# A change to a kernel

A Trainium2 kernel in raw Bass. Each change is traced through the code before it is run; then its result is given, and at the end why.

## The inputs

From the reference program:

~~~python
kernel_name = 'mk_xattn_ffn_d1_seqx_r8_ae4e09'
~~~

The reference program's inputs, by name, type and shape:

~~~text
x: float32 [8, 128, 128]
ctx_1024: float32 [8, 128, 128]
L0_xattn_wq: float32 [128, 128]
L0_xattn_bq: float32 [128]
L0_xattn_wk: float32 [128, 128]
L0_xattn_bk: float32 [128]
L0_xattn_wv: float32 [128, 128]
L0_xattn_bv: float32 [128]
L0_xattn_wo: float32 [128, 128]
L0_xattn_bo: float32 [128]
L0_ffn_norm_scale: float32 [128]
L0_ffn_gate_w: float32 [32, 128]
L0_ffn_gate_b: float32 [32]
L0_ffn_w1: float32 [32, 256, 128]
L0_ffn_b1: float32 [32, 256]
L0_ffn_w2: float32 [32, 128, 128]
L0_ffn_b2: float32 [32, 128]
~~~

## The kernel

This version passes the check below. Parts that the changes do not touch are left out, as marked.

~~~python
from contextlib import ExitStack
import numpy as np
import concourse.bass as bass
from concourse import mybir
F32 = mybir.dt.float32
BF16 = mybir.dt.bfloat16
I32 = mybir.dt.int32
U32 = mybir.dt.uint32
ALU = mybir.AluOpType
ACT = mybir.ActivationFunctionType
AX = mybir.AxisListType
P = 128
B = 8
D = 128
H = 16
DK = D // H
G = 4
HP = H // 2
E = 32
K = 4
FF = 128
TOK = B * P
C = 64
UNITS = 64
TILES = 48
PAIRS = TILES // 2
FIRST = E
SINGLES = E // 2
DOUBLE = UNITS - TILES
WB = 8
PE_ROWS = (1, 3, 5, 7)
U = 4
ITEMS = [(0,), (1,)] + [(2 * q, 2 * q + 1) for q in range(1, PAIRS)]
START = 3
BEFORE = [sum(map(len, ITEMS[:i])) for i in range(len(ITEMS) + 1)]
PARTS = ((0, 1), (1, 4), (4, 8))
ROW = D + 4
LIMIT = 7.0
ROUND = 3.0 * 2.0 ** 22
ALPHA = 1.702
EPS = 1e-5
C_ID, C_TRI, C_IOTA, C_BASE, C_CODE, C_P, C_DUMMY = 0, 128, 256, 288, 320, 352, 353
C_PAIR = C_DUMMY + TILES
C_NEXT, C_HALF, C_PART, C_MASK = C_PAIR + 1, C_PAIR + 2, C_PAIR + 3, C_PAIR + 4
C_BQ, C_BK, C_BV, C_END = C_MASK + 4, C_MASK + 8, C_MASK + 9, C_MASK + 11
C_BQF = C_MASK + 10
GH = H // G
SLOTS = 3
SUMMED = B - 3
def sent_back(i):
    return 16 * sum(len(ITEMS[j]) for j in range(i % U, i + 1, U))
def fetched(q):
    return 32 * (q // U + 1) - (16 if q % U == 0 else 0)
# ... lines 54 to 74 left out
def blank_rows():
    r = np.zeros((C, E, ROW), np.float32)
    r[:, :, D] = K * TOK + C * np.arange(E)[None, :] + np.arange(C)[:, None]
    return r
def build(nc, x, ctxT, wqkvT, woT, bo, scale, gateT, gate_b, w12T, b12, blank, consts, out):
    ctx = ExitStack()
    def sb(name, shape, dt=F32):
        return ctx.enter_context(nc.sbuf_tensor(name, shape, dt))
    def sem(name):
        return ctx.enter_context(nc.semaphore(name))
    with ctx:
        routed = nc.dram_tensor("routed", (E * TOK, ROW), F32, kind="Internal").ap()
        returned = nc.dram_tensor("returned", (K * TOK + C * E + TILES * P, D), F32, kind="Internal").ap()
# ... lines 88 to 98 left out
        cst = sb("cst", [P, C_END])
# ... lines 100 to 107 left out
        sel = sb("sel", [P, GH, P], BF16)
        id_bf = sb("id_bf", [P, P], BF16)
# ... lines 110 to 113 left out
        ident = cst[:, C_ID:C_ID + P]
# ... lines 115 to 125 left out
        mx = sb("mx", [P, G, 32], BF16)
        mx_words = mx[:, :, :].bitcast(F32)
        mx_parts = mx[:, :, :].rearrange("p g (c two) -> p g c two", two=2)
        mT_sb = sb("mT_sb", [P, P], BF16)
        pT = sb("pT", [P, 2, 2, HP // 2, P])
# ... lines 131 to 168 left out
        plan = sb("plan", [UNITS, 4])
        ecol = sb("ecol", [UNITS, 1])
        e_hot = sb("e_hot", [UNITS, E])
        junk = sb("junk", [UNITS, 2, E])
        base_i = sb("base_i", [UNITS, 1])
        cnt_i = sb("cnt_i", [UNITS, 1])
        a_i = sb("a_i", [UNITS, 1])
        m_i = sb("m_i", [UNITS, 1])
        r0_i = sb("r0_i", [UNITS, 1])
        diag = sb("diag", [UNITS, 4, UNITS])
        tab = sb("tab", [1, 2, UNITS], I32)
        inv = sb("inv", [P, 3, TILES])
        aside = sb("aside", [P, TILES])
        xt = sb("xt", [P, TILES, ROW])
        xtT = sb("xtT", [P, 2, 2, P])
        glu = sb("glu", [P, 2, 2, FF])
        lin = sb("lin", [P, 2, 2, FF])
        sg = sb("sg", [P, 2, 2, FF])
        gs = sb("gs", [P, 2, 2, FF])
        hid = sb("hid", [P, 2, 2, FF])
        hidT = sb("hidT", [P, 2, 2, P])
        dest_all = sb("dest_all", [P, TILES], U32)
        fin = w12_sb[:, :, :].rearrange("p e c -> p (e c)")[:, 0:B * K * D].rearrange("p (b k d) -> p b k d", b=B, k=K)
        acc = y_all
        y_slots = [pT[:, i // 2, 1, 2 * (i % 2):2 * (i % 2) + 2, :] for i in range(U)]
        scores = [ctx.enter_context(nc.psum_tensor(f"scores{i}", [P, 1024], F32)) for i in range(2)]
        bank = [scores[0][:, 0:512], scores[0][:, 512:1024], scores[1][:, 0:512], scores[1][:, 512:1024]]
        bank += [ctx.enter_context(nc.psum_tensor(f"bank{i}", [P, 512], F32))[:, :] for i in range(4, 8)]
        mT_ps = [bank[4][:, 0:P], bank[6][:, 0:P]]
        v_ps = bank[7][:, 0:2 * D].rearrange("p (r d) -> p r d", r=2)
        onT_ps = bank[6][:, P:2 * P]
        wo_ps = bank[5][:, P:P + D]
        tT_ps = bank[5][:, 2 * P:3 * P]
        g_ps = bank[5][:, 3 * P:3 * P + E]
        rank_ps = bank[6][:, 2 * P:2 * P + E]
        bo_ps = bank[5][:, 0:P]
        tT_late = bank[1][:, 0:P]
        g_late = bank[0][:, 0:E]
        cst_ld = sem("cst_ld")
        qa_mm = sem("qa_mm")
        qb_mm = sem("qb_mm")
        kT_mm = sem("kT_mm")
        v_mm = sem("v_mm")
        qa_done = sem("qa_done")
        qb_done = sem("qb_done")
        kT_done = sem("kT_done")
        max_done = [sem("max_done0"), sem("max_done1")]
        split_done = [sem("split_done0"), sem("split_done1")]
        bo_mm = sem("bo_mm")
        bo_done = sem("bo_done")
        mT_mm = [sem("mT_mm0"), sem("mT_mm1")]
        mT_done = [sem("mT_done0"), sem("mT_done1")]
        rows_done = sem("rows_done")
        wqkv_ld = sem("wqkv_ld")
        ln_ld = sem("ln_ld")
        wo_ld = sem("wo_ld")
        ffw_ld = sem("ffw_ld")
        bias_ld = sem("bias_ld")
        filled = sem("filled")
        const_set = sem("const_set")
        pool_set = sem("pool_set")
        st1_done = sem("st1_done")
# ... lines 231 to 254 left out
        onT_mm = sem("onT_mm")
        onT_done = sem("onT_done")
        wo_mm = sem("wo_mm")
        x2_done = sem("x2_done")
# ... lines 259 to 319 left out
        def counts_of(e):
            return m_bf[:, max(e - SUMMED, 0), :]
        def table(engine, kind, row, start, count, top):
            _, vals = nc.values_load_multi_w_load_instructions(
                tab[0:1, row, bass.ds(start, count)], engines=(kind,), min_val=0, max_val=top,
                skip_runtime_bounds_check_because="the plan clamps the expert to E-1 and the row to the expert's")
            return list(vals)
        def load_starts(engine, j):
            starts = routed.rearrange("(e r) c -> r e c", e=E)[0:C]
            if j >= 2:
                engine.wait_ge(xs_ld[j % 2], 16 * (j // 2))
            engine.dma_start(xt[C:P, 4 * j:4 * j + 4, :], starts[:, 4 * j:4 * j + 4, :]).then_inc(xs_ld[j % 2], 16)
        def load_kept(engine, b):
            src = returned[0:K * TOK, :].rearrange("(b p k) d -> b p k d", k=K, p=P)
            engine.dma_start(fin[:, b, :, :], src[b]).then_inc(fin_ld[b], 16)
        def store_out(engine, b):
            engine.wait_ge(acc_done[b], K)
            engine.dma_start(out[b * P:(b + 1) * P, :], acc[:, b, :]).then_inc(out_st, 16)
        def weighted_sum(engine, bs):
            engine.wait_ge(w_done, 1)
            engine.wait_ge(xr_done, B)
            for k in range(K):
                for b in bs:
                    if k:
                        engine.wait_ge(acc_done[b], k)
                    else:
                        engine.wait_ge(fin_ld[b], 16)
                    engine.scalar_tensor_tensor(out=acc[:, b, :], in0=fin[:, b, k, :], scalar=w_all[:, b, k:k + 1],
                                                in1=acc[:, b, :] if k else xr[:, b, :],
                                                op0=ALU.mult, op1=ALU.add).then_inc(acc_done[b], 1)
        @block.sync
        def _(sp):
# ... lines 352 to 402 left out
        def _(pool):
            pool.memset(half_neg[:, :], -0.5).then_inc(pool_set, 1)
            pool.memset(v_ext[:, :, :, :], 0.0).then_inc(pool_set, 1)
            pool.memset(mx[:, :, :], 0.0).then_inc(pool_set, 1)
            pool.memset(rows[:, :, :, D:ROW], 0.0).then_inc(pool_set, 1)
            pool.memset(bias_tab[:, :], 0.0).then_inc(btab_set, 1)
# ... lines 409 to 411 left out
            def root_one(i):
                lo, hi = PARTS[i]
                pool.wait_ge(ve1_done, i + 1)
                pool.tensor_tensor(rs1[:, lo:hi], ve1[:, lo:hi], half_neg[:, 0:hi - lo], ALU.pow).then_inc(rs1_done, 1)
            def add_bo(lo, hi):
                pool.wait_ge(bo_done, 1)
                for b in range(lo, hi):
                    pool.tensor_tensor(xbo[:, b, :], x_sb[:, b, :], bo_full[:, :], ALU.add).then_inc(xbo_done, 1)
            root_one(0)
            root_one(1)
            pool.wait_ge(cst_ld, 16)
            pool.tensor_scalar(m_sum[:, :], cst[:, C_BASE:C_BASE + E], 1.0 / P, None, ALU.mult).then_inc(msum_done, 1)
            pool.tensor_scalar(less_base[:, :], cst[:, C_BASE:C_BASE + E], -1.0 / P, None, ALU.mult).then_inc(msum_done, 1)
            pool.tensor_scalar(oh_first[:, :], cst[:, C_IOTA:C_IOTA + E], cst[:, C_PART:C_PART + 1], None,
                               ALU.is_equal).then_inc(btab_set, 1)
            for i in range(3):
                pool.wait_ge(x_ld[i], 16)
# ... lines 429 to 436 left out
            def split_again():
                pool.wait_ge(s_mm[0], 4)
                pool.wait_ge(btab_part, 2)
                pool.wait_ge(bres_done, 1)
                pool.tensor_tensor(b_res[0:E, 1, :], b_res[0:E, 0, :], bias_tab[0:E, :], ALU.subtract).then_inc(bres_done, 1)
            def scatter(r, ks):
                pool.wait_ge(rows_done, r + 1)
                pool.wait_ge(pos_done, r + 1)
                pool.wait_ge(filled, 16)
                pool.sem_inc(pool_turn, 1)
                for k in ks:
                    pool.indirect_dma_start(
                        out=routed, out_offset=bass.IndirectOffsetOnAxis(ap=pos[:, r % SLOTS, k:k + 1], axis=0),
                        in_=rows[:, r % SLOTS, k, :], in_offset=None).then_inc(sent[r % SLOTS], 16)
            def root(c):
                if c >= 1:
                    pool.wait_ge(rows_done, c)
                    pool.wait_ge(g_done, c)
                if c < B - 2:
                    pool.wait_ge(mv2_done, c + 1)
                    pool.tensor_scalar(ve2[:, :], mv2[:, 1:2], 1.0 + EPS, EPS * EPS, ALU.mult,
                                       ALU.add).then_inc(ve2_done, 1)
                pool.wait_ge(ve2_done, c + 1)
                pool.tensor_tensor(rs2[:, :], ve2[:, :], half_neg[:, 0:1], ALU.pow).then_inc(rs2_done, 1)
            def write_codes(r):
                if r >= SLOTS:
                    pool.wait_ge(sent[r % SLOTS], 16 * K * (r // SLOTS))
                pool.sem_inc(pool_turn, 1)
                pool.tensor_copy(rows[:, r % SLOTS, :, D], cst[:, C_CODE + K * r:C_CODE + K * (r + 1)]).then_inc(code_set, 1)
            def add_counts(r):
                pool.wait_ge(rank_mm, r + 1)
                pool.tensor_tensor(m_sum[:, :], m_sum[:, :], counts_of(r), ALU.add).then_inc(msum_done, 1)
                pool.wait_ge(code_set, r + 1)
# ... lines 470 to 502 left out
        def _(act):
            act.dma_start(wqkv_sb[:, :], wqkvT).then_inc(wqkv_ld, 16)
            act.dma_start(cst[:, :], consts).then_inc(cst_ld, 16)
            ctx_rows = ctxT.rearrange("i (b t) -> i b t", b=B)
            act.dma_start(cT_all[:, 1:4, :], ctx_rows[:, 1:4]).then_inc(c_ld[1], 16)
            act.dma_start(bo_sb[:, :], bo.to_broadcast([P, D])).then_inc(ln_ld, 16)
            act.dma_start(sc_sb[:, :], scale.to_broadcast([P, D])).then_inc(ln_ld, 16)
            act.dma_start(gb_sb[:, :], gate_b.to_broadcast([P, E])).then_inc(ln_ld, 16)
            def copy(dst, src):
                return act.activation(dst, src, ACT.Copy)
            def by_row(src):
                return src.rearrange("p (b s) -> p b s", s=P)
            def take_y(i, src):
                lo, hi = PARTS[i]
                act.wait_ge(yT_mm, i + 1)
                copy(yT_all[:, lo:hi, :], by_row(src)).then_inc(yT_done, 1)
            def take_q(src):
                act.wait_ge(qa_mm, 1)
                for j in range(GH // 2):
                    act.activation(qm[:, 4:8, j, :], by_row(src), ACT.Identity, bias=cst[:, C_BQ + j:C_BQ + j + 1],
                                   scale=cst[:, C_MASK + j:C_MASK + j + 1]).then_inc(qa_done, 1)
            def take_k(i, src):
                lo, hi = PARTS[i]
                act.wait_ge(kT_mm, i + 1)
                act.activation(kT_sb[:, lo:hi, :], by_row(src), ACT.Identity,
                               bias=cst[:, C_BK:C_BK + 1]).then_inc(kT_done, 1)
            def take_v(r):
                act.wait_ge(v_mm, max(r + 1, 2))
                copy(v_ext[:, r % 2, :, 0:DK], v_ps[:, r % 2, :].rearrange("p (h d) -> p h d", h=H)).then_inc(v_done, 1)
            def round_bias(i):
                n = (3 - i) * E
                if i == 0:
                    act.wait_ge(bias_ld, 16)
                    act.wait_ge(btab_set, 1)
                else:
                    act.wait_ge(bres_done, i)
                src = b_res[0:n, i - 1, :] if i else b_sb[:, :]
                copy(bias_tab[0:n, :], src).then_inc(btab_part, 1)
            def exp_half(half, r):
                act.wait_ge(st_mm[half], r + 1)
                act.activation(pT[:, half, :, :, :], scores[half][:, :].rearrange("p (j i s) -> p j i s", j=2, i=HP // 2),
                               ACT.Exp, scale=float(DK) ** -0.5).then_inc(exp_done[half], 1)
            take_y(0, bank[0][:, 0:P])
            act.wait_ge(cst_ld, 16)
            take_k(0, bank[4][:, 0:P])
            def take_x2(c):
                act.wait_ge(tmp_done, c + 1)
                copy(x2[:, c, :], wo_ps).then_inc(x2_done, 1)
            def write_rows(c):
                if c >= SLOTS:
                    act.wait_ge(sent[c % SLOTS], 16 * K * (c // SLOTS))
                act.wait_ge(rs2_done, c + 1)
                act.activation(rows[:, c % SLOTS, :, 0:D], tmp[:, None, :].to_broadcast([P, K, D]), ACT.Copy,
                               scale=rs2[:, 0:1]).then_inc(rows_done, 1)
            def take_on(c):
                act.wait_ge(onT_mm, c + 1)
                copy(onT[:, :], onT_ps).then_inc(onT_done, 1)
            def take_o(b):
                act.wait_ge(pv_mm, b + 1)
                copy(oT[:, :, :], bank[7]).then_inc(oT_done, 1)
            def take_t(c, src):
                act.wait_ge(tT_mm, c + 1)
                copy(tT[:, :], src).then_inc(tT_done, 1)
            for s in range(B):
# ... lines 567 to 571 left out
                if b >= 0:
                    exp_half(1, b)
                act.wait_ge(mT_mm[0], a + 1)
                copy(mT_sb[0:64, :], mT_ps[0][0:64, :]).then_inc(mT_done[0], 1)
                if s == 0:
                    take_k(1, bank[6][:, P:4 * P])
# ... lines 578 to 588 left out
                if c >= 1:
                    take_t(c, tT_ps)
                act.wait_ge(mT_mm[1], a + 1)
                copy(mT_sb[64:128, :], mT_ps[1][64:128, :]).then_inc(mT_done[1], 1)
                if s == 0:
                    take_k(2, bank[7])
# ... lines 595 to 622 left out
            def take_rows(i):
                act.wait_ge(xtT_mm, i + 1)
                n = len(ITEMS[i])
                copy(xtT[:, i % 2, 0:n, :], bank[4 + i % 2][:, 0:n * P].rearrange("p (h s) -> p h s", h=n)).then_inc(xtT_done, 1)
# ... lines 627 to 647 left out
            def fetch(u):
                if u % 4 == 0:
                    second.extend(table(act, mybir.EngineType.Activation, 0, TILES + u, 4, E - 1))
                act.dma_start(wb[:, u // 2, u % 2, :], w12T[:, bass.ds(second[u], 1), :]).then_inc(wb_ld[u // 4], 16)
            def spread_weights(j):
                if j == 0:
                    act.wait_ge(w_done, 1)
                for m in (2 * j, 2 * j + 1):
                    r, k = m // K, m % K
                    act.activation(diag_w[:, r, k, :], ident, ACT.Copy,
                                   scale=w_all[:, PE_ROWS[r], k:k + 1]).then_inc(diag_w_done, 1)
# ... lines 659 to 677 left out
        def _(pe):
            def busy(k, b=7):
                for _ in range(k):
                    pe.matmul(bank[b], ones_bf[:, :], ones_bf[:, None, :].to_broadcast([P, 4, P]), start=True, stop=True)
            pe.wait_ge(const_set, 1)
            busy(9)
            def turn_y(i, dst):
                lo, hi = PARTS[i]
                pe.wait_ge(y_done, hi)
                for b in range(lo, hi):
                    ins = pe.transpose(dst[:, (b - lo) * P:(b - lo + 1) * P], y_all[:, b, :], ident)
                ins.then_inc(yT_mm, 1)
            def project_k(i, dst):
                lo, hi = PARTS[i]
                pe.wait_ge(c_ld[i], 16)
                pe.matmul(dst, wqkv_sb[:, D:2 * D], cT_all[:, lo:hi, :], start=True, stop=True).then_inc(kT_mm, 1)
            def project_q(i, dst):
                lo, hi = PARTS[i]
                pe.wait_ge(yT_done, i + 1)
                return pe.matmul(dst, wqkv_sb[:, 0:D], yT_all[:, lo:hi, :], start=True, stop=True)
            def project_v(r):
                pe.matmul(v_ps[:, r % 2, :], cT_all[:, r, :], wqkv_sb[:, 2 * D:3 * D], start=True, stop=True).then_inc(v_mm, 1)
            def group(g):
                return slice(32 * g, 32 * g + 32)
            def plain(g, r, j):
                return pe.matmul(bank[g][:, j * P:(j + 1) * P], qm[group(g), r, j, :], kT_sb[group(g), r, :],
                                 start=True, stop=True)
            def shift(g, j):
                pe.matmul(bank[g][:, j * P:(j + 1) * P], sel[group(g), j, :], mT_sb[group(g), :], start=True, stop=False)
            def shifted(g, r, j):
                return pe.matmul(bank[g][:, j * P:(j + 1) * P], kT_sb[group(g), r, :], qm[group(g), r, j, :],
                                 start=False, stop=True)
            def scores_block(half, row_plain, row_shifted):
                mine, other = (2 * half, 2 * half + 1), (2 - 2 * half, 3 - 2 * half)
                def shifts(j):
                    if row_shifted is not None:
                        for g in other:
                            shift(g, j)
                def products(j):
                    if row_shifted is not None:
                        for g in other:
                            ins = shifted(g, row_shifted, j)
                        if j == GH - 1:
                            ins.then_inc(st_mm[1 - half], 1)
                def plains(j):
                    if row_plain is not None:
                        for g in mine:
                            ins = plain(g, row_plain, j)
                        if j == GH - 1:
                            ins.then_inc(s_mm[half], 1)
                shifts(0)
                products(0)
                shifts(1)
                plains(0)
                plains(1)
                products(1)
                plains(2)
                shifts(2)
                plains(3)
                products(2)
                shifts(3)
                products(3)
            def weigh_values(half, par):
                for g in range(2):
                    for j in range(GH):
                        ins = pe.matmul(bank[7][32 * j:32 * j + 32, (2 * half + g) * P:(2 * half + g + 1) * P],
                                        v_ext[:, par, GH * (2 * half + g) + j, :], pT[:, half, g, j, :], start=True, stop=True)
                return ins
            def turn_max(half, r):
                pe.wait_ge(split_done[half], r + 1)
                pe.matmul(mT_ps[half][64 * half:64 * half + 64, :], mx[:, 2 * half:2 * half + 2, :], id_bf[:, :],
                          start=True, stop=True).then_inc(mT_mm[half], 1)
            def turn_on(c):
                pe.wait_ge(on_done, c + 1)
                pe.transpose(onT_ps, on[:, :], ident).then_inc(onT_mm, 1)
            def project_o(c):
                pe.wait_ge(xbo_done, c + 1)
                pe.matmul(wo_ps, ident, xbo[:, c, :], start=True, stop=False)
                pe.wait_ge(onT_done, c + 1)
                pe.matmul(wo_ps, onT[:, :], wo_sb[:, :], start=False, stop=True).then_inc(wo_mm, 1)
            def rank(e):
                pe.wait_ge(m_done, e + 1)
                pe.wait_ge(msum_done, min(e, SUMMED) + 2)
                pe.matmul(rank_ps, tri_bf[:, :], counts_of(e), start=True, stop=False)
                for late in range(SUMMED, e):
                    pe.matmul(rank_ps, ones_bf[:, :], counts_of(late), start=False, stop=False)
                pe.matmul(rank_ps, ones_bf[:, :], m_sum[:, :], start=False, stop=True).then_inc(rank_mm, 1)
            def turn_o(b):
                pe.wait_ge(oT_done, b + 1)
                for g in range(G):
                    ins = pe.transpose(bank[4][:, g * P:(g + 1) * P], oT[:, g, :], ident)
                ins.then_inc(o_mm, 1)
            def turn_t(c, dst):
                pe.wait_ge(tmp_done, c + 1)
                pe.transpose(dst, tmp[:, :], ident).then_inc(tT_mm, 1)
            def gate(c, dst):
                pe.wait_ge(tT_done, c + 1)
                pe.matmul(dst, tT[:, :], gate_sb[:, :], start=True, stop=True).then_inc(gate_mm, 1)
            pe.wait_ge(wqkv_ld, 16)
            project_k(0, bank[4][:, 0:P])
            pe.wait_ge(cst_ld, 16)
            turn_y(0, bank[0])
            busy(1)
            project_q(0, bank[2][:, 0:P]).then_inc(qb_mm, 1)
            busy(2)
            for s in range(B):
                a, b, c, e = s, s - 1, s - 2, s - 3
                if s == 0:
                    pe.wait_ge(kT_done, 1)
                    pe.wait_ge(qb_done, 1)
                if s == 1:
                    pe.wait_ge(kT_done, 2)
                    pe.wait_ge(qb_done, 4)
                if s == 4:
                    pe.wait_ge(qa_done, 2)
                    pe.wait_ge(qb_done, 8)
                if b >= 0:
                    pe.wait_ge(exp_done[0], b + 1)
                    pe.wait_ge(mT_done[1], b + 1)
                scores_block(0, a, b if b >= 0 else None)
                if s == 0:
                    scores_block(1, 0, None)
                    turn_y(1, bank[5])
                    project_k(1, bank[6][:, P:4 * P])
                    project_v(0)
                    project_v(1)
                    pe.wait_ge(const_set, 4)
                    turn_max(0, 0)
                    project_q(1, bank[5][:, 0:3 * P]).then_inc(qb_mm, 1)
                if s == 1:
                    pe.wait_ge(const_set, 5)
                    pe.wait_ge(wo_ld, 32)
                    pe.matmul(bo_ps, cst[:, C_BV:C_BV + 1].to_broadcast([P, P]), wo_sb[:, :],
                              start=True, stop=True).then_inc(bo_mm, 1)
                    pe.wait_ge(kT_done, 3)
                if c >= 0:
                    turn_on(c)
                if b >= 0:
                    if b >= 1:
                        pe.wait_ge(oT_done, b)
                    pe.wait_ge(v_done, b + 2 if b + 2 < B else B)
                    weigh_values(0, b % 2)
                if c >= 0:
                    if c >= 1:
                        pe.wait_ge(g_done, c)
                        project_o(c)
                if s >= 1:
                    turn_max(0, a)
                if b >= 0:
                    pe.wait_ge(exp_done[1], b + 1)
                    weigh_values(1, b % 2).then_inc(pv_mm, 1)
                if e >= 0:
                    rank(e)
                pe.wait_ge(mT_done[0], a + 1)
                scores_block(1, a if s else None, a)
                if s == 0:
                    pe.wait_ge(kT_done, 2)
                    turn_max(1, 0)
                    pe.wait_ge(v_done, 2)
                    project_k(2, bank[7])
                else:
                    if s == 1:
                        pe.wait_ge(bo_done, 1)
                        turn_y(2, bank[5])
                    if c == 0:
                        pe.wait_ge(qa_done, 2)
                        pe.wait_ge(qb_done, 8)
                        project_o(0)
                    turn_o(b)
                    if a < B - 1:
                        project_v(a + 1)
                    if c >= 1:
                        pe.wait_ge(x2_done, c + 1)
                        turn_t(c, tT_ps)
                    if e >= 0:
                        pe.wait_ge(plhot_done, e + 1)
                    turn_max(1, a)
                    if s == 1:
                        project_q(2, bank[5]).then_inc(qa_mm, 1)
                    if c == 0:
                        pe.wait_ge(x2_done, 1)
                        turn_t(c, tT_ps)
                    if c >= 0:
                        gate(c, g_ps)
            pe.wait_ge(exp_done[0], B)
            pe.wait_ge(mT_done[1], B)
            turn_on(B - 2)
            scores_block(0, None, B - 1)
            pe.wait_ge(onT_done, B - 1)
            rank(B - 3)
            pe.wait_ge(g_done, B - 2)
            project_o(B - 2)
            pe.wait_ge(oT_done, B - 1)
            weigh_values(0, (B - 1) % 2)
            pe.wait_ge(exp_done[1], B)
            weigh_values(1, (B - 1) % 2).then_inc(pv_mm, 1)
            turn_t(B - 2, tT_late)
            busy(1, 3)
            turn_o(B - 1)
            gate(B - 2, g_late)
            busy(2, 3)
            pe.wait_ge(plhot_done, B - 2)
            turn_on(B - 1)
            pe.wait_ge(x2_done, B - 1)
            busy(2, 3)
            project_o(B - 1)
            rank(B - 2)
            busy(3, 3)
            turn_t(B - 1, tT_late)
            busy(2, 3)
            pe.wait_ge(g_done, B - 1)
            gate(B - 1, g_late)
            busy(5, 3)
            pe.wait_ge(plhot_done, B - 1)
            rank(B - 1)
            pe.matmul(bank[7][0:UNITS, 0:E], ones_bf[:, 0:UNITS], m_sum[:, :], start=True, stop=False)
            for late in range(SUMMED, B):
                pe.matmul(bank[7][0:UNITS, 0:E], ones_bf[:, 0:UNITS], counts_of(late), start=False, stop=False)
            pe.matmul(bank[7][0:UNITS, 0:E], ones_bf[:, 0:UNITS], less_base[:, :], start=False, stop=True).then_inc(cnt_mm, 1)
            pe.wait_ge(plan_step, 2)
            busy(9)
            pe.wait_ge(diag_done, 1)
            pe.wait_ge(plhot_done, B)
            pe.matmul(bank[6][:, 0:4 * UNITS], ones_f[0:UNITS, :], diag[:, :, :], start=True, stop=True).then_inc(plan_mm, 1)
            def turn_rows(i):
                q = ITEMS[i][0] // 2
                if i == 0:
                    pe.wait_ge(first_ld, 16)
                else:
                    pe.wait_ge(xa_ld[q % U], fetched(q))
                if q >= SINGLES:
                    pe.wait_ge(xb_ld[(q - SINGLES) % 2], 32 * ((q - SINGLES) // 2 + 1))
                else:
                    pe.wait_ge(xs_ld[q // 2 % 2], 16 * (q // 4 + 1))
                for h, t in enumerate(ITEMS[i]):
                    ins = pe.transpose(bank[4 + i % 2][:, h * P:(h + 1) * P], xt[:, t, 0:D], ident)
                ins.then_inc(xtT_mm, 1)
            def bias(dst, t, cols):
                q, h = t // 2, t % 2
                u = TILES + 2 * (q - SINGLES) + h
                hot_b = oh_unit[:, u:u + 1] if q >= SINGLES else oh_first[:, t:t + 1]
                pe.matmul(dst[0:C, :], oh_unit[:, t:t + 1].to_broadcast([P, C]), bias_tab[:, cols], start=True, stop=False)
                pe.matmul(dst[C:P, :], hot_b.to_broadcast([P, C]), bias_tab[:, cols], start=True, stop=False)
            def product(dst, t, src, cols):
                q, h = t // 2, t % 2
                w_b = wb[:, q - SINGLES, h, cols] if q >= SINGLES else w12_sb[:, t, cols]
                pe.matmul(dst[0:C, :], src[:, 0:C], w12_sb[:, bass.ds(first_of[t], 1), cols], start=False, stop=True)
                return pe.matmul(dst[C:P, :], src[:, C:P], w_b, start=False, stop=True)
            def pstep(i):
                par = i % 2
# ... lines 928 to 945 left out
                if i >= 1:
# ... lines 947 to 955 left out
                    for h in range(len(ITEMS[i - 1])):
                        pe.transpose(bank[6 + h][:, 0:P], hid[:, 1 - par, h, :], ident).then_inc(hidT_mm, 1)
                    if START <= i < len(ITEMS) - 1:
                        pe.wait_ge(xtT_done, i)
                        turn_rows(i + 1)
                    for h, t in enumerate(ITEMS[i - 1]):
                        if h:
                            bias(sums[h], t, slice(2 * FF, 2 * FF + D))
                        pe.wait_ge(hidT_done, BEFORE[i - 1] + h + 1)
                        ins = product(sums[h], t, hidT[:, 1 - par, h, :], slice(2 * FF, 2 * FF + D))
                    ins.then_inc(y_mm, 1)
            pe.wait_ge(ffw_ld, 16 * B)
# ... lines 968 to 986 left out
            for i, b in enumerate(PE_ROWS):
                pe.matmul(bank[i][:, 0:D], ident, xr[:, b, :], start=True, stop=False)
            busy(24)
            for i, b in enumerate(PE_ROWS):
                pe.wait_ge(fin_ld[b], 16)
                for k in range(K):
                    ins = pe.matmul(bank[i][:, 0:D], diag_w[:, i, k, :], fin[:, b, k, :], start=False, stop=k == K - 1)
                ins.then_inc(weighed_mm, 1)
        @block.vector
        def _(dve):
            dve.memset(ones_bf[:, :], 1.0).then_inc(const_set, 1)
            dve.memset(ones_f[:, :], 1.0).then_inc(const_set, 1)
            def stats(lo, hi):
                for b in range(lo, hi):
                    dve.bn_stats(st1[:, b, :], x_sb[:, b, :]).then_inc(st1_done, 1)
            def variance(lo, hi):
                for b in range(lo, hi):
                    dve.wait_ge(st1_done, b + 1)
                    dve.bn_aggr(mv1[:, b, :], st1[:, b, :]).then_inc(mv1_done, 1)
                dve.wait_ge(mv1_done, hi)
                dve.tensor_scalar(ve1[:, lo:hi], mv1[:, lo:hi, 1], EPS, None, ALU.add).then_inc(ve1_done, 1)
            def normalise(i):
                dve.wait_ge(rs1_done, i + 1)
                for b in range(*PARTS[i]):
                    dve.tensor_scalar(y_all[:, b, :], x_sb[:, b, :], mv1[:, b, 0:1], rs1[:, b:b + 1],
                                      ALU.subtract, ALU.mult).then_inc(y_done, 1)
            def take_q(r, src, js):
                shape = [P, js.stop - js.start, P]
                dve.scalar_tensor_tensor(out=qm[:, r, js, :], in0=src[:, None, :].to_broadcast(shape),
                                         scalar=cst[:, C_BQF:C_BQF + 1],
                                         in1=cst[:, C_MASK + js.start:C_MASK + js.stop, None].to_broadcast(shape),
                                         op0=ALU.add, op1=ALU.mult).then_inc(qb_done, 1)
            dve.wait_ge(x_ld[0], 16)
            stats(0, 1)
            variance(0, 1)
            normalise(0)
            dve.wait_ge(x_ld[1], 16)
            stats(1, 4)
            variance(1, 4)
            dve.wait_ge(cst_ld, 16)
            dve.wait_ge(qb_mm, 1)
            take_q(0, bank[2][:, 0:P], slice(0, GH))
            normalise(1)
            dve.tensor_copy(id_bf[:, :], ident).then_inc(const_set, 1)
            dve.tensor_scalar(sel[:, :, :], cst[:, C_IOTA:C_IOTA + GH, None].to_broadcast([P, GH, P]),
                              cst[:, C_PAIR:C_PAIR + 1], -1.0, ALU.is_equal, ALU.mult).then_inc(const_set, 1)
            def row_max(half, r):
                mine = slice(2 * half, 2 * half + 2)
                dve.wait_ge(s_mm[half], r + 1)
                if r >= 1:
                    dve.wait_ge(mT_mm[half], r)
                dve.tensor_reduce(mx_words[:, mine, 0:GH], scores[half][:, :].rearrange("p (g j t) -> p g j t", g=2, j=GH),
                                  AX.X, ALU.max).then_inc(max_done[half], 1)
                dve.wait_ge(max_done[half], r + 1)
                dve.tensor_tensor(mx_parts[:, mine, 0:GH, 0], mx_words[:, mine, 0:GH], mx_parts[:, mine, 0:GH, 1],
                                  ALU.subtract).then_inc(split_done[half], 1)
            def row_counts(e):
                dve.wait_ge(hot_done, e + 1)
                if e <= SUMMED:
                    dve.wait_ge(msum_done, e + 2)
                with nc.allow_low_precision(reason="sums of at most four zeros and ones are exact"):
                    dve.tensor_reduce(counts_of(e), hot[:, :, :].rearrange("p k e -> p e k"), AX.X,
                                      ALU.add).then_inc(m_done, 1)
            def row_stats(c):
                dve.wait_ge(wo_mm, c + 1)
                dve.bn_stats(st2[:, :], wo_ps).then_inc(st2_done, 1)
                dve.wait_ge(st2_done, c + 1)
                if c >= 1:
                    dve.wait_ge(ve2_done, c)
                dve.bn_aggr(mv2[:, :], st2[:, :]).then_inc(mv2_done, 1)
                if c >= B - 2:
                    dve.wait_ge(mv2_done, c + 1)
                    dve.wait_ge(rs2_done, c)
                    dve.tensor_scalar(ve2[:, :], mv2[:, 1:2], 1.0 + EPS, EPS * EPS, ALU.mult, ALU.add).then_inc(ve2_done, 1)
            def row_scaled(c):
                dve.wait_ge(mv2_done, c + 1)
                if c >= 1:
                    dve.wait_ge(tT_mm, c)
                    dve.wait_ge(rows_done, c)
                dve.scalar_tensor_tensor(out=tmp[:, :], in0=wo_ps, scalar=mv2[:, 0:1],
                                         in1=sc_sb[:, :], op0=ALU.subtract, op1=ALU.mult).then_inc(tmp_done, 1)
            def row_places(e):
                dve.wait_ge(rank_mm, e + 1)
                dve.tensor_tensor(pl_hot[:, :, :], hot[:, :, :], rank_ps[:, None, :].to_broadcast([P, K, E]),
                                  ALU.mult).then_inc(plhot_done, 1)
                dve.wait_ge(plhot_done, e + 1)
                if e >= SLOTS:
                    dve.wait_ge(sent[e % SLOTS], 16 * K * (e // SLOTS))
                with nc.allow_low_precision(reason="row numbers below 2**15 are exact"):
                    dve.tensor_reduce(pos[:, e % SLOTS, :], pl_hot[:, :, :], AX.X, ALU.add).then_inc(pos_done, 1)
            def row_values(b):
                o16 = bank[4].rearrange("p (h d) -> p h d", h=H)
                dve.wait_ge(o_mm, b + 1)
                dve.reciprocal(rden[:, :, :], o16[:, :, DK:DK + 1]).then_inc(rden_done, 1)
                dve.wait_ge(rden_done, b + 1)
                if b >= 1:
                    dve.wait_ge(onT_mm, b)
                dve.tensor_tensor(on[:, :].rearrange("p (h d) -> p h d", h=H), o16[:, :, 0:DK],
                                  rden[:, :, :].to_broadcast([P, H, DK]), ALU.mult).then_inc(on_done, 1)
            def row_choice(c, src):
                dve.wait_ge(gate_mm, c + 1)
                dve.wait_ge(rs2_done, c + 1)
                dve.scalar_tensor_tensor(out=g_sb[:, :], in0=src, scalar=rs2[:, 0:1], in1=gb_sb[:, :],
                                         op0=ALU.mult, op1=ALU.add).then_inc(g_done, 1)
                dve.wait_ge(g_done, c + 1)
                dve.sem_inc(dve_turn, 1)
                dve.max(top[:, c, :], g_sb[:, :]).then_inc(top_done, 1)
                dve.wait_ge(top_done, c + 1)
                dve.max_index(topi[:, :], top[:, c, :], g_sb[:, :]).then_inc(topi_done, 1)
                dve.wait_ge(topi_done, c + 1)
                dve.tensor_tensor(hot[:, :, :], cst[:, None, C_IOTA:C_IOTA + E].to_broadcast([P, K, E]),
                                  topi[:, 0:K, None].to_broadcast([P, K, E]), ALU.is_equal).then_inc(hot_done, 1)
            dve.wait_ge(pool_set, 4)
            for s in range(B):
                a, b, c, e = s, s - 1, s - 2, s - 3
                row_max(0, a)
                if s == 1:
                    dve.wait_ge(bo_mm, 1)
                    dve.wait_ge(ln_ld, 48)
                    dve.tensor_tensor(bo_full[:, :], bo_ps, bo_sb[:, :], ALU.add).then_inc(bo_done, 1)
                    normalise(2)
                if s == 2:
                    dve.wait_ge(qa_done, 2)
                    for r in range(4, 8):
                        take_q(r, bank[5][:, (r - 4) * P:(r - 3) * P], slice(GH // 2, GH))
                if e >= 0:
                    row_counts(e)
                if c >= 1:
                    row_stats(c)
                    row_scaled(c)
                if e >= 0:
                    row_places(e)
                row_max(1, a)
                if c == 0:
                    row_stats(c)
                    row_scaled(c)
                if s == 0:
                    dve.wait_ge(qb_mm, 2)
                    for r in range(1, 4):
                        take_q(r, bank[5][:, (r - 1) * P:r * P], slice(0, GH))
                    dve.wait_ge(x_ld[2], 16)
                    stats(4, 8)
                    variance(4, 8)
                    dve.tensor_copy(tri_bf[:, :], cst[:, C_TRI:C_TRI + P]).then_inc(const_set, 1)
                    dve.memset(ones_e[:, :], 1.0).then_inc(const_set, 1)
                if b >= 0:
                    row_values(b)
# ... lines 1134 to 1147 left out
            row_places(B - 1)
            dve.tensor_tensor(ew[:, :, :], top[:, :, 0:K], top[:, :, 0:1].to_broadcast([P, B, K]),
                              ALU.subtract).then_inc(wsub_done, 1)
            dve.wait_ge(cnt_mm, 1)
            dve.tensor_scalar(share[:, :], bank[7][0:UNITS, 0:E], 1.0 / C, 0.5 / C - 0.5 - 1.0 / C, ALU.mult,
                              ALU.add).then_inc(plan_step, 1)
            dve.tensor_copy(cnt[:, :], bank[7][0:UNITS, 0:E]).then_inc(plan_step, 1)
# ... lines 1155 to 1158 left out
            dve.wait_ge(plan_step, 4)
            dve.tensor_tensor_scan(incl[:, :], ones_e[:, :], nt[:, :], 0.0, ALU.mult, ALU.add).then_inc(plan_step, 1)
            dve.wait_ge(plan_step, 5)
            dve.tensor_tensor(excl[:, :], incl[:, :], nt[:, :], ALU.subtract).then_inc(plan_step, 1)
            dve.tensor_scalar(past[:, :], incl[:, :], cst[0:UNITS, C_P:C_P + 1], None, ALU.is_le).then_inc(plan_step, 1)
            dve.wait_ge(plan_step, 7)
            dve.tensor_reduce(ecol[:, :], past[:, :], AX.X, ALU.add).then_inc(plan_step, 1)
            dve.wait_ge(plan_step, 8)
            dve.tensor_scalar(plan[:, 0:1], ecol[:, :], float(E - 1), None, ALU.min).then_inc(plan_step, 1)
            dve.wait_ge(plan_step, 9)
            dve.tensor_scalar(e_hot[:, :], cst[0:UNITS, C_IOTA:C_IOTA + E], plan[:, 0:1], None,
                              ALU.is_equal).then_inc(plan_step, 1)
            dve.wait_ge(plan_step, 10)
            dve.tensor_tensor_reduce(out=junk[:, 0, :], in0=e_hot[:, :], in1=excl[:, :], scale=1.0, scalar=0.0,
                                     op0=ALU.mult, op1=ALU.add, accum_out=base_i[:, :]).then_inc(plan_step, 1)
            dve.tensor_tensor_reduce(out=junk[:, 1, :], in0=e_hot[:, :], in1=cnt[:, :], scale=1.0, scalar=0.0,
                                     op0=ALU.mult, op1=ALU.add, accum_out=cnt_i[:, :]).then_inc(plan_step, 1)
            dve.wait_ge(plan_step, 12)
            dve.tensor_scalar(a_i[:, :], base_i[:, :], cst[0:UNITS, C_NEXT:C_NEXT + 1], -float(C), ALU.subtract,
                              ALU.mult).then_inc(plan_step, 1)
            dve.tensor_scalar(m_i[:, :], cnt_i[:, :], -float(C), 0.0, ALU.add, ALU.max).then_inc(plan_step, 1)
            dve.wait_ge(plan_step, 14)
            dve.tensor_tensor(r0_i[:, :], a_i[:, :], m_i[:, :], ALU.min).then_inc(plan_step, 1)
            dve.wait_ge(plan_step, 15)
            dve.scalar_tensor_tensor(out=plan[:, 1:2], in0=plan[:, 0:1], scalar=float(TOK), in1=r0_i[:, :],
                                     op0=ALU.mult, op1=ALU.add).then_inc(plan_step, 1)
            dve.tensor_tensor(plan[:, 2:3], a_i[:, :], r0_i[:, :], ALU.subtract).then_inc(plan_step, 1)
            dve.tensor_tensor(plan[:, 3:4], cnt_i[:, :], r0_i[:, :], ALU.subtract).then_inc(plan_step, 1)
            dve.wait_ge(plan_step, 18)
            dve.tensor_tensor(diag[:, :, :], cst[0:UNITS, None, C_ID:C_ID + UNITS].to_broadcast([UNITS, 4, UNITS]),
                              plan[:, :, None].to_broadcast([UNITS, 4, UNITS]), ALU.mult).then_inc(diag_done, 1)
            dve.wait_ge(plan_mm, 1)
            tab_flat = tab[:, :, :].rearrange("p a i -> p (a i)")
            known = UNITS + FIRST
            dve.tensor_copy(tab_flat[:, 0:known], bank[6][0:1, 0:known]).then_inc(tab_done, 1)
            dve.tensor_scalar(oh_unit[:, :], bank[6][:, 0:UNITS], cst[:, C_PART:C_PART + 1], None,
                              ALU.is_equal).then_inc(inv_done, 1)
            fours = tab_flat[:, known:2 * UNITS].rearrange("p (d i) -> p d i", i=4)
            for a in range(2):
# ... lines 1198 to 1200 left out
            for part, units in ((slice(0, C), slice(0, TILES)), (slice(C, P), slice(TILES, UNITS))):
                low, high = (bank[6][part, a * UNITS:(a + 1) * UNITS][:, units] for a in (2, 3))
                n = units.stop - units.start
                dve.tensor_scalar(inv[part, 0, 0:n], low, cst[part, C_HALF:C_HALF + 1], None, ALU.is_gt).then_inc(inv_done, 1)
                dve.tensor_scalar(inv[part, 1, 0:n], high, cst[part, C_HALF:C_HALF + 1], None,
                                  ALU.is_le).then_inc(inv_done, 1)
# ... lines 1207 to 1211 left out
            dve.wait_ge(btab_set, 3)
            dve.tensor_tensor(aside[0:C, :], inv[0:C, 2, :], cst[0:C, C_DUMMY:C_DUMMY + TILES], ALU.mult).then_inc(aside_done, 1)
            dve.tensor_tensor(aside[C:P, FIRST:TILES], inv[C:P, 2, 0:DOUBLE], cst[C:P, C_DUMMY + FIRST:C_DUMMY + TILES],
                              ALU.mult).then_inc(aside_done, 1)
            dve.wait_ge(aside_done, 2)
            dve.wait_ge(x2_done, B)
# ... lines 1218 to 1229 left out
            dve.tensor_tensor(w_all[:, :, :], ew[:, :, :], rsw[:, :, None].to_broadcast([P, B, K]),
                              ALU.mult).then_inc(w_done, 1)
            def pstep(i):
                par, n, t = i % 2, len(ITEMS[i]), ITEMS[i][0]
# ... lines 1234 to 1240 left out
                dve.wait_ge(sg_done, i + 1)
                dve.tensor_tensor(gs[mine], glu[mine], sg[mine], ALU.mult).then_inc(gs_done, 1)
                dve.wait_ge(gs_done, i + 1)
                if i >= 2:
                    dve.wait_ge(hidT_mm, BEFORE[i - 1])
                dve.scalar_tensor_tensor(out=hid[mine], in0=lin[mine], scalar=1.0, in1=gs[mine],
                                         op0=ALU.add, op1=ALU.mult).then_inc(hid_done, 1)
            def residual(b):
                if b == 0:
                    dve.wait_ge(rs3_done, 1)
                    dve.tensor_scalar(a3[:, :], rs3[:, :], 1.0, None, ALU.add).then_inc(a3_done, 1)
                    dve.tensor_tensor(c3[:, :], mv3[:, :, 0], rs3[:, :], ALU.mult).then_inc(a3_done, 1)
                    dve.wait_ge(a3_done, 2)
                dve.tensor_scalar(xr[:, b, :], x2[:, b, :], a3[:, b:b + 1], c3[:, b:b + 1],
                                  ALU.mult, ALU.subtract).then_inc(xr_done, 1)
            for i in range(len(ITEMS)):
                pstep(i)
# ... lines 1258 to 1262 left out
def kernel(x, ctx_1024, L0_xattn_wq, L0_xattn_bq, L0_xattn_wk, L0_xattn_bk, L0_xattn_wv, L0_xattn_bv,
# ... lines 1264 to 1270 left out
    arrays = {
# ... lines 1272 to 1279 left out
        "b12": np.tile(np.concatenate([b1, b2], axis=1), (3, 1)),
# ... lines 1281 to 1285 left out
    args = {k: nc.dram_tensor(f"in_{k}", v.shape, mybir.dt.from_np(v.dtype), kind="ExternalInput").ap()
            for k, v in arrays.items()}
    out = nc.dram_tensor("out_0", (TOK, D), F32, kind="ExternalOutput").ap()
# ... lines 1289 to 1292 left out
~~~

## The check

Each version is built for the chip and then run in the instruction-level simulator with its race detector on. The run must end, and the outputs must be finite and agree with the reference within bounds. A version can fail by a data race, a semaphore race, a deadlock, NaN or inf, wrong values, a read of memory that it has not written, or a refusal by the build. The simulator fills memory that was never written with NaN and refuses most reads of bytes that still belong to an earlier tile.

## Change 1, to the kernel above

~~~diff
--- before.py
+++ after.py
@@ -196,7 +196,7 @@
         bank += [ctx.enter_context(nc.psum_tensor(f"bank{i}", [P, 512], F32))[:, :] for i in range(4, 8)]
         mT_ps = [bank[4][:, 0:P], bank[6][:, 0:P]]
         v_ps = bank[7][:, 0:2 * D].rearrange("p (r d) -> p r d", r=2)
-        onT_ps = bank[6][:, P:2 * P]
+        onT_ps = bank[4][:, P:2 * P]
         wo_ps = bank[5][:, P:P + D]
         tT_ps = bank[5][:, 2 * P:3 * P]
         g_ps = bank[5][:, 3 * P:3 * P + E]
@@ -745,8 +745,11 @@
                 return ins
             def turn_max(half, r):
                 pe.wait_ge(split_done[half], r + 1)
-                pe.matmul(mT_ps[half][64 * half:64 * half + 64, :], mx[:, 2 * half:2 * half + 2, :], id_bf[:, :],
-                          start=True, stop=True).then_inc(mT_mm[half], 1)
+                if r == 0:
+                    pe.matmul(mT_ps[half][64 * half:64 * half + 64, :], mx[:, 2 * half:2 * half + 2, :], id_bf[:, :],
+                              start=True, stop=True).then_inc(mT_mm[half], 1)
+                else:
+                    pe.matmul(mT_ps[half], mx[:, :, :], id_bf[:, :], start=True, stop=True).then_inc(mT_mm[half], 1)
             def turn_on(c):
                 pe.wait_ge(on_done, c + 1)
                 pe.transpose(onT_ps, on[:, :], ident).then_inc(onT_mm, 1)
@@ -810,8 +813,6 @@
                     pe.matmul(bo_ps, cst[:, C_BV:C_BV + 1].to_broadcast([P, P]), wo_sb[:, :],
                               start=True, stop=True).then_inc(bo_mm, 1)
                     pe.wait_ge(kT_done, 3)
-                if c >= 0:
-                    turn_on(c)
                 if b >= 0:
                     if b >= 1:
                         pe.wait_ge(oT_done, b)
@@ -859,9 +860,9 @@
                         turn_t(c, tT_ps)
                     if c >= 0:
                         gate(c, g_ps)
+                    turn_on(b)
             pe.wait_ge(exp_done[0], B)
             pe.wait_ge(mT_done[1], B)
-            turn_on(B - 2)
             scores_block(0, None, B - 1)
             pe.wait_ge(onT_done, B - 1)
             rank(B - 3)
@@ -1020,16 +1021,15 @@
             stats(0, 1)
             variance(0, 1)
             normalise(0)
+            dve.wait_ge(cst_ld, 16)
+            dve.tensor_copy(id_bf[:, :], ident).then_inc(const_set, 1)
+            dve.tensor_scalar(sel[:, :, :], cst[:, C_IOTA:C_IOTA + GH, None].to_broadcast([P, GH, P]),
+                              cst[:, C_PAIR:C_PAIR + 1], -1.0, ALU.is_equal, ALU.mult).then_inc(const_set, 1)
+            dve.wait_ge(qb_mm, 1)
+            take_q(0, bank[2][:, 0:P], slice(0, GH))
             dve.wait_ge(x_ld[1], 16)
             stats(1, 4)
             variance(1, 4)
-            dve.wait_ge(cst_ld, 16)
-            dve.wait_ge(qb_mm, 1)
-            take_q(0, bank[2][:, 0:P], slice(0, GH))
-            normalise(1)
-            dve.tensor_copy(id_bf[:, :], ident).then_inc(const_set, 1)
-            dve.tensor_scalar(sel[:, :, :], cst[:, C_IOTA:C_IOTA + GH, None].to_broadcast([P, GH, P]),
-                              cst[:, C_PAIR:C_PAIR + 1], -1.0, ALU.is_equal, ALU.mult).then_inc(const_set, 1)
             def row_max(half, r):
                 mine = slice(2 * half, 2 * half + 2)
                 dve.wait_ge(s_mm[half], r + 1)
@@ -1100,6 +1100,8 @@
             for s in range(B):
                 a, b, c, e = s, s - 1, s - 2, s - 3
                 row_max(0, a)
+                if s == 0:
+                    normalise(1)
                 if s == 1:
                     dve.wait_ge(bo_mm, 1)
                     dve.wait_ge(ln_ld, 48)
~~~

### Trace

1. The hunks, in order:
   - `onT_ps` moves from `bank[6][:, P:2 * P]` to `bank[4][:, P:2 * P]`. Bank 4 also holds `mT_ps[0]` and the `turn_o` output.
   - `turn_max`: for `r >= 1` one matmul uses all of `mx` and writes 128 partitions of `mT_ps[half]` (bank 4 or bank 6).
   - The PE's `if c >= 0: turn_on(c)` after the first scores block is removed.
   - `turn_on(b)` is added at the end of the `else` branch (s >= 1), and the tail's `turn_on(B - 2)` goes.
   - DVE preamble: `id_bf`, `sel` and `take_q(0, ...)` come before `stats(1, 4)`.
   - `normalise(1)` moves to s = 0, after `row_max(0, 0)`.

2. Preamble: is each read still preceded by its writer? `dve.wait_ge(cst_ld, 16)` now stands before the `id_bf` copy, and `take_q(0, ...)` still follows `wait_ge(qb_mm, 1)`. `const_set` still counts ones_bf, ones_f, id_bf, sel, tri, ones_e. The PE's waits for 4 and 5 therefore mean the same instructions.

3. Could `normalise(1)` after `row_max(0, 0)` form a cycle? `row_max(0, 0)` needs `s_mm[0]` at 1, from `scores_block(0, 0, None)`. That block waits for `kT_done` 1 and `qb_done` 1, both reachable with part 0 alone. The PE asks for `y_done` 4 only in `turn_y(1, bank[5])`, after both blocks of s = 0. `rs1_done` 2 comes from Pool's `root_one(1)`, which needs `variance(1, 4)`, and that stays earlier. No cycle.

4. Wide `turn_max`, reads. Does `turn_max(0, a)` read groups 2 and 3 of `mx` while `row_max(1, a)` rewrites them? `row_max(1, a)` waits for `s_mm[1]` a+1, from `scores_block(1, ...)`. The PE enters that block after `pe.wait_ge(mT_done[0], a + 1)`, and ACT raises that after `mT_mm[0]` a+1. For a = 1 the chain is mT_mm[0] 2, mT_done[0] 2, s_mm[1] 2, so the write comes last. The older contents, from `row_max(1, a-1)`, were complete at `split_done[1]` a, for which `turn_max(1, a-1)` waited.
   The other direction: `turn_max(1, a)` reads groups 0 and 1. `row_max(0, a+1)` waits for `s_mm[0]` a+2, and its block starts after `mT_done[1]` a+1. Ordered too. Pool's memset covers the unused words with zeros, so the wide product is finite.

5. Wide `turn_max`, shape and output. `mx[:, :, :]` has 4 × 32 = 128 stationary columns and `id_bf` has 128 moving columns, giving 128 × 128 fp32, 512 bytes per partition within one bank. ACT copies only partitions 0–63 of `mT_ps[0]` and 64–127 of `mT_ps[1]`, which carry the same values as before. In bank 6, `plhot_done` e+1 precedes `turn_max(1, a)`, so DVE has finished with `rank_ps`.

6. `turn_on(b)` at the end of s: is bank 4 free? It waits for `on_done` b+1, raised by `row_values(b)` after its bank 4 reads. The `mT_sb[0:64]` copy is covered by `mT_done[0]` a+1. DVE reaches `row_values(b)` after `o_mm` b+1, which `turn_o(b)` raises earlier in the same PE trip. The trips give b = 0 at s = 1, b = 3 at s = 4 and b = 6 = B-2 at s = 7. Every row is turned once, the last by the tail's `turn_on(B - 1)`.

7. The new neighbour: `take_on(c)` on ACT reads bank 4 columns 128–255, and the next PE write to bank 4 is `turn_max(0, a)` of the next trip, columns 0–127. Does anything put the read first? The columns are disjoint, but the Trainium skill's PSUM page says a PE write and a ScalarE read collide in one bank and quadrant even at disjoint columns, and that guarding goes by bank and quadrant. The wide write covers all four quadrants.
   At s = 4, c = 2: `project_o(2)` stands before `turn_max(0, 4)` and contains `pe.wait_ge(onT_done, 3)`, which follows the read. Closed for every s from 3 to 7.

8. At s = 2, c = 0, the branch is `if c >= 1: ... project_o(c)`, so it is skipped. `project_o(0)` runs later, under `if c == 0` after `scores_block(1, ...)`. Hence from `turn_on(0)`, at the end of s = 1, to `turn_max(0, 2)` the PE has no wait on `onT_done`.
   The PE's waits in that stretch are `exp_done[0]` 2, `mT_done[1]` 2, `oT_done` 1, `v_done` 3 and `split_done[0]` 3. Do any of these imply `take_on(0)`?

9. ACT's call of `take_on` is in a left-out part. Its place is bounded by the version that passed. There `turn_on(0)` was issued at s = 2 after the PE's wait for `exp_done[0]` 2, so `take_on(0)` must follow `exp_half(0, 1)` on ACT, or that version would hang. The diff changes no ACT line, so `exp_done[0]` 2 does not cover the read.
   `mT_done[1]` 2 belongs to ACT's trip s = 1, and `oT_done` 1 was already awaited by `turn_o(0)` in that trip. `v_done` 3 is `take_v(2)`, fed by `project_v(2)` at s = 1. Its call is unseen, but the printed lines from `exp_half(1, b)` to the `mT_sb[0:64]` copy hold none.
   `split_done[0]` 3 comes from DVE `row_max(0, 2)`, which waits only for `s_mm[0]` 3 and `mT_mm[0]` 2, both PE increments. Nothing printed carries `onT_done` 1.

10. Does some other structure save it? `wait_ge(onT_done, c + 1)` for c = 0 comes only in the later `project_o(0)`. Before the change `onT_ps` was in bank 6, whose next PE write at s = 2 was `turn_max(1, 2)`, after `project_o(0)`. The move to bank 4 puts `turn_max(0, 2)` first. By likely timing, ACT's short copy ends during the scores block and `row_max`, but that is no ordering.

11. Remaining places. In the tail, `turn_o(B - 1)` rewrites bank 4 after `pe.wait_ge(onT_done, B - 1)`, so `take_on(6)` is covered. `turn_on(B - 1)` waits for `on_done` 8, and `project_o(B - 1)` waits for `onT_done` 8 before later use of bank 4. The `onT` buffer is safe, since `turn_on(1)` follows `project_o(0)` on the PE at s = 2, and matmuls complete in order.

12. Weighing: values, counts and progress all hold. The single fault found is at s = 2, where `turn_max(0, 2)` writes bank 4 unordered with ACT's `take_on(0)` read of that bank. The forecast is a PSUM bank conflict reported as a data race. The doubt is whether the detector judges it by order or by simulated overlap, and the hidden ACT lines.

Verdict before the run: it fails with a data race (chance of passing: 25 in 100).

### Result

The version failed with a data race.

~~~text
PsumBankConflict: PSUM bank conflict (core 0): PE WRITE(bank4) and the earlier Activation READ(bank4) both use PSUM bank 4, partitions 0-31, and nothing orders them: the earlier instruction is Activation instruction #27 and engine PE is only synchronized with Activation instructions through #24.
Prior Instruction I-1120 : ACT Activation wait:S[onT_mm]>=1 out=[dt.float32@onT_set:[[128, 128], [1, 128]]] in=[dt.float32@bank4_set+128:[[512, 128], [1, 128]], 0, 1, 0] func=ActivationFunctionType.Copy  update:S[onT_done]++1
Current Instruction I-1908 :  PE Matmult wait:S[split_done0]>=3 out=[dt.float32@bank4_set:[[512, 128], [1, 128]]] in=[dt.bfloat16@id_bf_set:[[128, 128], [1, 128]], dt.bfloat16@mx_set:[[128, 128], [1, 128]]] start_tensor_calc=True stop_tensor_calc=True tile_size=(128, 128) tile_position=(0, 0)  update:S[mT_mm0]++1
~~~

## Why change 1 failed

Another version passed the same check. Against the failing version:

~~~diff
--- before.py
+++ after.py
@@ -822,6 +822,8 @@
                     if c >= 1:
                         pe.wait_ge(g_done, c)
                         project_o(c)
+                if c == 0:
+                    pe.wait_ge(onT_done, 1)
                 if s >= 1:
                     turn_max(0, a)
                 if b >= 0:
~~~

The message names the pair. ACT's `copy(onT[:, :], onT_ps)` with `wait:S[onT_mm]>=1` is `take_on(0)`, reading bank 4 from column 128. PE's matmul with `wait:S[split_done0]>=3` is `turn_max(0, 2)`, writing columns 0–127 of bank 4. The columns are disjoint, yet the message applies a bank conflict, and the Trainium skill's PSUM page likewise counts bank × quadrant, not address. Both span 128 partitions.

`turn_on(0)` now ends trip s = 1. Before `turn_max(0, 2)`, PE waits only for `exp_done[0]` 2, `mT_done[1]` 2, `oT_done` 1, `v_done` 3 and `split_done[0]` 3. None reaches `take_on(0)`: PE is synchronized through Activation #24, and the read is #27. For c >= 1, `project_o(c)` waits for `onT_done` c + 1 first; for c = 0, `project_o(0)` comes after `scores_block(1, ...)`.

In the passing kernel `onT_ps` lay in bank 6, whose next PE write, `turn_max(1, 2)`, followed `project_o(0)` and its wait.

The repair's `if c == 0: pe.wait_ge(onT_done, 1)` cures it: the copy must finish before `turn_max(0, 2)` issues.

A chip can be harmed: the PSUM page says such an overlap raises `PSUM_COLLISION` and mostly returns wrong data to the reader. Whether the two overlap in time on a chip is not run.

The trace in hindsight. The forecast was right. Steps 8 and 9 decided it: `onT_done` has no wait between `turn_on(0)` and `turn_max(0, 2)`, and no other wait implies it.

Step 9 has one false phrase: `row_max(0, 2)` "waits only for `s_mm[0]` 3 and `mT_mm[0]` 2". It also waits for `max_done[0]` 3, which DVE itself increments, so the conclusion stands.

Step 9 rested on left-out ACT lines for the places of `take_on` and `take_v`. The message (#27 against #24) confirms that no wait covers the read. Step 10's "likely timing" is a guess. Step 3's "both blocks of s = 0" leaves out a third call, `scores_block(1, None, 0)`, which comes after `turn_y(1, bank[5])`; its finding of no cycle stands, since `row_max(0, 0)` needs only the first block.

The result settles step 12's doubt: the detector reports the missing order itself. No second fault was named.

To carry over. When a PSUM region moves to another bank, list every engine's accesses to the new bank by bank and quadrant, and check in each early trip that the wait ordering them is not inside a branch skipped there, as `if c >= 1` was at c = 0.
